# A change to a kernel

A Trainium2 kernel in raw Bass. Each change is traced through the code before it is run; then its result is given, and at the end why.

## The inputs

The reference program's inputs, by name, type and shape:

~~~text
x: float32 [10000, 1024]
src: int32 [12500]
dst: int32 [12500]
L0_gnn_W: float32 [1024, 1024]
L0_gnn_b: float32 [1024]
L0_ffn_ln_g: float32 [1024]
L0_ffn_ln_b: float32 [1024]
L0_ffn_w1: float32 [64, 1024]
L0_ffn_w2: float32 [1024, 64]
~~~

## The kernel

This version passes the check below. Parts that the changes do not touch are left out, as marked.

~~~python
from contextlib import ExitStack
import concourse.bass as bass
from concourse import mybir
from concourse.alu_op_type import AluOpType as ALU
F32, F16, BF16, I32 = mybir.dt.float32, mybir.dt.float16, mybir.dt.bfloat16, mybir.dt.int32
ACT = mybir.ActivationFunctionType
AX = mybir.AxisListType.X
RMAX = bass.bass_isa.ReduceOp.max
P = 128
N, D, H, E = 10000, 1024, 64, 12500
DC = D // P
TILES = -(-N // P)
LAST = TILES - 1
TAIL = N - LAST * P
PAIRS = -(-TILES // 2)
GROUP = 2 * P
EP, EC = 125, 100
assert EP * EC == E
# ... lines 19 to 22 left out
ZS = 0.125
SAMPLE = 8
RANK1 = N * D - 10188799
RANK2 = N * H - 636799
SRANK = RANK1 * SAMPLE * P / N
SLO, SHI = float(round(SRANK * 1.08)), float(round(SRANK * 0.92))
# ... lines 29 to 35 left out
        self.last = isinstance(i, int) and 4 * i + c == LAST
# ... lines 37 to 58 left out
        self.eng, self.sem, self.base, self.n, self.outer = eng, sem, 0, 0, []
    def link(self, ins, alone=False):
        self.n += 1
        ins.then_inc(self.sem, 1)
        if alone:
            wait_alone(self.eng, self.sem, self.base + self.n)
        else:
            self.eng.wait_ge(self.sem, self.base + self.n)
    def enter(self, i, first, per):
        self.outer.append((self.base, self.n, per))
        self.base, self.n = self.base + self.n - first * per + per * i, 0
    def leave(self, turns):
        base, n, per = self.outer.pop()
        assert self.n == per, (self.n, per)
        self.base, self.n = base, n + turns * per
def build(nc, x_in, src_in, dst_in, w_in, b_in, lng_in, lnb_in, w1_in, w2_in, out):
    top = ExitStack()
    def dram(name, shape, dt=F32):
        return nc.dram_tensor(name, shape, dt, kind="Internal").ap()
    x1_dram, h2_dram = dram("x1_rows", (N, D)), dram("h2_rows", (N, D))
    dis_dram = dram("dis_table", (NPAD, 1))
    own_dram = dram("own_table", (NPAD, 1))
    def sb(ctx, name, shape, dt=F32):
        return ctx.enter_context(nc.sbuf_tensor(name, shape, dt))
    def ps(ctx, name, shape, dt=F32):
        return ctx.enter_context(nc.psum_tensor(name, shape, dt))
    def sem(ctx, name):
        return ctx.enter_context(nc.semaphore(name))
    iota = sb(top, "iota", [P, GROUP])
    ones = sb(top, "ones", [P, P])
    ones16 = sb(top, "ones16", [P, P], F16)
    dis8 = sb(top, "dis8", [P, TILES])
    own8 = sb(top, "own8", [P, TILES])
    dout = sb(top, "dout", [P, TILES])
    edge_row = sb(top, "edge_row", [P, PAIRS], I32)
    edge_key = sb(top, "edge_key", [P, PAIRS])
    w1T = sb(top, "w1T", [P, DC, H], BF16)
    w2T = sb(top, "w2T", [P, D], BF16)
    gam = sb(top, "gam", [P, 2])
    flags = sb(top, "flags", [P, 3], I32)
    mag = sb(top, "mag", [P, 1])
    eps_x = sb(top, "eps_x", [P, 1])
    eps_xx = sb(top, "eps_xx", [P, 1])
    amax = sb(top, "amax", [P, 2])
    wsc = sb(top, "wsc", [P, 1])
    kap = sb(top, "kap", [P, 8])
    lay = ExitStack()
    Whi = sb(lay, "Whi", [P, DC, D], F16)
    Wlo = sb(lay, "Wlo", [P, DC, D], F16)
    ident = sb(lay, "ident", [P, P], F16)
    lng = sb(lay, "lng", [P, D])
    lnb = sb(lay, "lnb", [P, D])
    cand = sb(lay, "cand", [P, TILES * 8])
    over = sb(lay, "over", [P, TILES])
    brk = sb(lay, "brk", [P, 2])
    nhigh = sb(lay, "nhigh", [P, 1])
    with ExitStack() as c:
        ei = sb(c, "ei", [EP, 2, EC], I32)
        parts = sb(c, "parts", [EP, 6, EC], I32)
        fl = sb(c, "fl", [EP, 6, EC])
        loop = sb(c, "loop", [EP, EC])
        nonloop = sb(c, "nonloop", [EP, EC])
        group = sb(c, "group", [EP, EC])
        rank = sb(c, "rank", [EP, EC])
        hot_lo = sb(c, "hot_lo", [EP, EC, P], BF16)
        room = sb(c, "room", [EP, EC * 2 * TILES], BF16)
        hot_hi = room[:, :].rearrange("p (c a t) -> p c a t", a=2, t=TILES)
        vals = room[:, 0:EC * 3 * PAIRS].rearrange("p (c a t) -> p c a t", a=3, t=PAIRS)
        hot_g = sb(c, "hot_g", [EP, PAIRS, EC])
        run = sb(c, "run", [EP, PAIRS, EC])
        ends = sb(c, "ends", [EP, 2, PAIRS])
        upper = sb(c, "upper", [EP, EP])
        base = sb(c, "base", [EP, PAIRS])
        small = sb(c, "small", [P, 16])
        smalli = sb(c, "smalli", [P, 4], I32)
        degs = sb(c, "degs", [P, 4, TILES])
        tab = sb(c, "tab", [P, 3, PAIRS])
# ... lines 136 to 141 stand in the diff
        w1q = sb(c, "w1q", [H, D], BF16)
        w2n = sb(c, "w2n", [P, DC, H])
        w2q = sb(c, "w2q", [P, DC, 2, H], BF16)
        junk = sb(c, "junk_prep", [P, D], BF16)
        pw = [ps(c, f"pw{i}", [P, D]) for i in range(2)]
        pdeg = ps(c, "pdeg", [P, 2 * TILES])
        ptab = ps(c, "ptab", [P, 3 * PAIRS])
        pcnt = ps(c, "pcnt", [P, 96])
# ... lines 150 to 165 stand in the diff
        with nc.Block() as block:
            @block.sync
            def _(sp):
                sp.dma_start(ei[:, 0, :], src_in.rearrange("(p c) -> p c", c=EC)).then_inc(s_edges, 16)
                sp.dma_start(ei[:, 1, :], dst_in.rearrange("(p c) -> p c", c=EC)).then_inc(s_edges, 16)
                sp.dma_start(wn[:, :, :], w_in.rearrange("(k p) d -> p k d", p=P)).then_inc(s_w, 16)
                sp.dma_start(bn[:, :], b_in.rearrange("(k p) -> p k", p=P),
                             allow_slow_non_contiguous=True).then_inc(s_w, 16)
                sp.dma_start(w1n[:, :], w1_in).then_inc(s_small, 16)
                sp.dma_start(w2n[:, :, :], w2_in.rearrange("(k p) h -> p k h", p=P)).then_inc(s_small, 16)
                sp.dma_start(lng[:, :], lng_in.partition_broadcast(P)).then_inc(s_small, 16)
                sp.dma_start(lnb[:, :], lnb_in.partition_broadcast(P)).then_inc(s_small, 16)
                sp.wait_ge(s_inv, 2)
                sp.dma_start(dis_dram.rearrange("(t p) a -> p (t a)", p=P), dis8[:, :],
                             allow_slow_non_contiguous=True).then_inc(s_tab, 16)
                sp.dma_start(own_dram.rearrange("(t p) a -> p (t a)", p=P), own8[:, :],
                             allow_slow_non_contiguous=True).then_inc(s_tab, 16)
                sp.wait_ge(s_tab, 32)
                sp.wait_ge(s_small, 64)
            @block.gpsimd
            def _(pool):
                nc.gpsimd.memset(flags[:, :], 0).then_inc(s_const, 1)
                nc.gpsimd.iota(iota[:, :], [[1, GROUP]], base=0, channel_multiplier=0,
                               allow_small_or_imprecise_dtypes=True).then_inc(s_const, 1)
                nc.gpsimd.memset(ones[:, :], 1.0).then_inc(s_const, 1)
                nc.gpsimd.memset(ones16[:, :], 1.0).then_inc(s_const, 1)
                nc.gpsimd.memset(ident[:, :], 0.0).then_inc(s_pool, 1)
                nc.gpsimd.memset(identf[:, :], 0.0).then_inc(s_pool, 1)
                nc.gpsimd.memset(identb[:, :], 0.0).then_inc(s_pool, 1)
                nc.gpsimd.memset(upper[:, :], 1.0).then_inc(s_pool, 1)
                pool.wait_ge(s_pool, 4)
                for m in (ident, identf, identb):
                    nc.gpsimd.affine_select(out=m[:, :], in_=m[:, :], compare_op=ALU.not_equal, fill=1.0, base=0,
                                            pattern=[[-1, P]], channel_multiplier=1).then_inc(s_const, 1)
                nc.gpsimd.affine_select(out=upper[:, :], in_=upper[:, :], compare_op=ALU.is_gt, fill=0.0, base=0,
                                        pattern=[[1, EP]], channel_multiplier=-1).then_inc(s_const, 1)
                nc.gpsimd.memset(mag[:, :], -MAGIC).then_inc(s_const, 1)
                nc.gpsimd.memset(eps_x[:, :], EPS_LN).then_inc(s_const, 1)
# ... lines 204 to 211 stand in the diff
                for k in range(DC):
# ... lines 213 to 219 stand in the diff
                nc.scalar.activation(junk[:, 0:DC * H], w2n[:, :, :].rearrange("p k h -> p (k h)"), ACT.Abs,
                                     accum_out=small[:, 5:6]).then_inc(s_abs, 1)
                act.wait_ge(s_deg, 1)
                act.wait_ge(s_const, 13)
                nc.scalar.activation(degs[:, 0, :], pdeg[:, 0:TILES], ACT.Sqrt, bias=ones[:, 0:1]).then_inc(s_std, 1)
                act.wait_ge(s_sc, 1)
                for d in range(DC):
                    act.wait_ge(s_wt, d + 1)
                    nc.scalar.activation(Whi[:, d, :], pw[d % 2][:, :], ACT.Copy, scale=small[:, 2:3]).then_inc(s_whi, 1)
                act.wait_ge(s_tt, 1)
                nc.scalar.activation(w1T[:, :, :].rearrange("p k h -> p (k h)"), pt[:, 0:DC * H], ACT.Copy).then_inc(s_tc, 1)
                act.wait_ge(s_tt, 2)
                nc.scalar.activation(w2T[:, :], pt[:, :], ACT.Copy).then_inc(s_tc, 1)
# ... lines 233 to 252 stand in the diff
                        pe.wait_ge(s_whi, d - 1)
                        pe.wait_ge(s_wlo, d - 1)
                    for k in range(DC):
# ... lines 256 to 264 stand in the diff
                                            start=True, stop=True, is_transpose=True)
                last.then_inc(s_tt, 1)
                pe.wait_ge(s_tc, 1)
                for k in range(DC):
# ... lines 269 to 274 stand in the diff
                v = nc.vector
                dve.wait_ge(s_edges, 32)
                dve.wait_ge(s_const, 13)
                for n, (a, op, k) in enumerate(((0, ALU.logical_shift_right, 7), (0, ALU.bitwise_and, P - 1),
                                                (0, ALU.logical_shift_right, 8), (0, ALU.bitwise_and, GROUP - 1),
# ... lines 280 to 338 stand in the diff
                st.link(v.reciprocal(degs[:, 1, :], degs[:, 0, :]))
                st.link(v.tensor_tensor(degs[:, 2, :], degs[:, 1, :], degs[:, 1, :], ALU.mult))
                st.link(v.tensor_tensor(degs[:, 2, :], degs[:, 2, :], degs[:, 3, :], ALU.mult))
                st.link(v.tensor_scalar(degs[:, 2, :], degs[:, 2, :], 1.5, ZS, ALU.add, ALU.mult))
                v.tensor_tensor(dis8[:, :], degs[:, 2, :], degs[:, 1, :], ALU.mult).then_inc(s_inv, 1)
                dve.wait_ge(s_inv, 1)
# ... lines 345 to 359 stand in the diff
                for n, (w, q, rows) in enumerate(((w1n[:, :], w1q[:, :], H), (w2n[:, :, :], w2q[:, :, 0, :], P))):
                    st.link(v.tensor_scalar(w, w, small[0:rows, 8 + n:9 + n], MAGIC, ALU.mult, ALU.add))
                    st.link(v.tensor_scalar(w, w, MAGIC - 1.0, MAGIC + 1.0, ALU.max, ALU.min))
                    if n == 0:
                        v.tensor_scalar(q, w, -MAGIC, None, ALU.add).then_inc(s_tq, 1)
# ... lines 365 to 370 stand in the diff
            self.bit = sb(ctx, name + "_bit", [P, 2], I32)
            self.trial = sb(ctx, name + "_trial", [P, width], I32)
            self.less = sb(ctx, name + "_less", [P, width], I32)
            self.cnt = sb(ctx, name + "_count", [P, width], count_dt)
            self.k = sb(ctx, name + "_rank", [P, width])
            self.ones = ones16 if count_dt == F16 else ones
            self.counted, self.summed = sem(ctx, name + "_counted"), sem(ctx, name + "_summed")
        def start(self, st):
            v = nc.vector
            v.memset(self.trial[:, :], 1 << self.top_bit)
            v.memset(self.bit[:, 0:1], 1 << self.top_bit)
            st.link(v.memset(self.bit[:, 1:2], 1 << (self.top_bit - 1)))
        def round(self, dve, st, total, n, count, first=False):
            v = nc.vector
            for j in range(self.w):
                last = count(self.cnt[:, j:j + 1], self.trial[:, j:j + 1].bitcast(F32))
                if j < self.w - 1:
                    st.link(last)
            last.then_inc(self.counted, 1)
            if not first:
                st.link(v.tensor_scalar(self.bit[:, :], self.bit[:, :], 1, None, ALU.logical_shift_right))
            dve.wait_ge(self.summed, n + 1)
            for j in range(self.w):
                last = v.scalar_tensor_tensor(out=self.less[:, j:j + 1], in0=total[:, j:j + 1], scalar=self.k[:, j:j + 1],
                                              in1=self.bit[:, 0:1], op0=ALU.is_lt, op1=ALU.mult)
            st.link(last)
            for j in range(self.w):
                last = v.scalar_tensor_tensor(out=self.trial[:, j:j + 1], in0=self.trial[:, j:j + 1],
                                              scalar=self.less[:, j:j + 1], in1=self.bit[:, 1:2],
                                              op0=ALU.bitwise_xor, op1=ALU.bitwise_or)
            st.link(last)
        def steps(self):
            return self.w + 2
        def rounds(self, dve, st, total, count):
            for n in range(31):
                self.round(dve, st, total, n, count, first=(n == 0))
        def sums(self, pe, total):
            for n in range(31):
                self.sum_up(pe, total, n)
        def sum_up(self, pe, total, n):
            pe.wait_ge(self.counted, n + 1)
            nc.tensor.matmul(total, self.ones[:, :], self.cnt[:, :], start=True, stop=True).then_inc(self.summed, 1)
    with ExitStack() as c:
        xs = sb(c, "xs", [P, 4, D])
        xg = sb(c, "xg", [P, 2, D])
        rowc = sb(c, "rowc", [P, 2], I32)
        dg = sb(c, "dg", [P, 2])
        hit = sb(c, "hit", [P, 2, GROUP], F16)
        z32 = sb(c, "z32", [P, D])
        zg32 = sb(c, "zg32", [P, D])
        zhi, zlo = sb(c, "zhi", [P, 2, D], F16), sb(c, "zlo", [P, 2, D], F16)
        zghi, zglo = sb(c, "zghi", [P, 2, D], F16), sb(c, "zglo", [P, 2, D], F16)
        yhi, ylo = sb(c, "yhi", [P, 2, D], F16), sb(c, "ylo", [P, 2, D], F16)
        x1 = sb(c, "x1", [P, 2, D])
        hs = sb(c, "hs", [P, 4, D])
        vs = sb(c, "vs", [P, 2, D])
        vsam = sb(c, "vsam", [P, SAMPLE, D])
        sam = sb(c, "sam", [P, SAMPLE * 16])
        mask = sb(c, "mask", [P, D])
        top8 = sb(c, "top8", [P, 4, 8])
        junk = sb(c, "junk_layers", [P, D], BF16)
        bst = {n: sb(c, "bst_" + n, [P, 12]) for n in "xge"}
        mv = {n: sb(c, "mv_" + n, [P, 4, 2]) for n in "xge"}
        std = {n: sb(c, "std_" + n, [P, 4]) for n in "xge"}
        rcp = {n: sb(c, "rcp_" + n, [P, 4]) for n in "xge"}
        cf = {n: sb(c, "cf_" + n, [P, 4, 2]) for n in "xge"}
        zT = [ps(c, f"zT{i}", [P, D]) for i in range(2)]
        prod = [ps(c, f"prod{i}", [P, D]) for i in range(2)]
        loaded = [sem(c, f"x_loaded{i}") for i in range(4)]
        gathered = [sem(c, f"neighbours_loaded{i}") for i in range(2)]
        x1_out = [sem(c, f"x1_stored{i}") for i in range(2)]
# ... lines 442 to 446 left out
        S = {n: sem(c, n) for n in names}
        find = Search(c, "sample", 2)
        def steps_over(eng, body, first, lo, hi, last, st=None, per=0, between=None, late=None, late_per=0):
# ... lines 450 to 474 left out
        with nc.Block() as block:
# ... lines 476 to 515 left out
            def _(pool):
                def gather(t):
                    o, j = t.po, t.half
                    after(pool, S["g_low_ready"], j - 1)
                    nc.gpsimd.tensor_copy(rowc[:, o:o + 1], edge_row[:, bass.ds(j, 1)]).then_inc(S["rows_picked"], 1)
# ... lines 521 to 527 left out
                def step(k):
                    f, b = k.plus(2), k.plus(-1)
                    if f.within(0, TILES):
# ... lines 531 to 533 left out
                        nc.gpsimd.tensor_tensor(zlo[:, f.odd, :], z32[:, :], zhi[:, f.odd, :], ALU.subtract)\
                            .then_inc(S["x_low_ready"], 1)
                    e = k.plus(3)
                    if e.odd == 0 and e.within(0, TILES):
# ... lines 538 to 540 left out
                        nc.gpsimd.tensor_tensor(zglo[:, e.po, :], zg32[:, :], zghi[:, e.po, :], ALU.subtract)\
# ... lines 542 to 553 left out
            def _(act):
                def root(n, ready, done, t, cnt, var_scale, eps):
                    act.wait_ge(S[ready], cnt)
                    nc.scalar.activation(std[n][:, t.slot:t.slot + 1], mv[n][:, t.slot, 1:2], ACT.Sqrt,
                                         bias=eps[:, 0:1], scale=var_scale).then_inc(S[done], 1)
                def z_of(n, t, cnt, rows, z, hi, slot, z_free, hi_free):
# ... lines 560 to 562 left out
                    nc.scalar.activation(z[:, :], rows, ACT.Identity, bias=c1, scale=c0).then_inc(S[n + "_z_ready"], 1)
                    after(act, S["turned"], hi_free)
                    nc.scalar.activation(hi[:, slot, :], rows, ACT.Identity, bias=c1, scale=c0).then_inc(S[n + "_high_ready"], 1)
                def step(k, late=False):
# ... lines 567 to 580 left out
                    if b.within(0, TILES):
# ... lines 582 to 584 left out
                        nc.scalar.activation(hs[:, b.slot, :], x1[:, b.odd, :], ACT.Identity, bias=cf["e"][:, b.slot, 1:2],
                                             scale=cf["e"][:, b.slot, 0:1]).then_inc(S["h0_ready"], 1)
                    t = k.plus(-2)
                    if t.within(0, TILES):
# ... lines 589 to 593 left out
                        nc.scalar.activation(v, hs[:, t.slot, :], ACT.Abs).then_inc(S["abs_ready"], 1)
# ... lines 595 to 603 left out
                def count(t, v, before):
                    rows = TAIL if t.last else P
                    after(act, S["layers_act_steps"], before)
                    nc.scalar.activation(junk[0:rows, :], v[0:rows, :], ACT.Sign, bias=nhigh[0:rows, 0:1],
                                         accum_out=over[0:rows, bass.ds(t.t, 1)]).then_inc(S["layers_act_steps"], 1)
# ... lines 609 to 618 left out
            def _(pe):
                def turn_over(t):
# ... lines 621 to 629 left out
                    for d in range(DC):
# ... lines 631 to 637 left out
                def multiply(t, chunks=range(DC)):
# ... lines 639 to 642 left out
                    for d in chunks:
                        dd = slice(d * P, (d + 1) * P)
                        for y, W in ((yhi, Whi), (yhi, Wlo), (ylo, Whi)):
                            for h in range(2):
                                hh = slice(h * 512, (h + 1) * 512)
                                last = nc.tensor.matmul(prod[t.odd][:, hh], y[:, t.odd, dd], W[:, d, hh],
                                                        start=(d == 0 and y is yhi and W is Whi),
                                                        stop=(d == DC - 1 and y is ylo))
                    if d == DC - 1:
# ... lines 652 to 661 left out
                for n in range(DC):
                    find.sum_up(pe, zT[SUMS][:, 0:2], n)
                    multiply(Tile(0, SAMPLE + 3), [n])
                for n in range(DC, SBITS):
# ... lines 666 to 676 left out
            def _(dve):
# ... lines 678 to 683 left out
                def coef(n, s, weight, ready):
# ... lines 685 to 687 left out
                    v.scalar_tensor_tensor(out=cf[n][:, s, 1:2], in0=mv[n][:, s, 0:1], scalar=cf[n][:, s, 0:1], in1=weight,
                                           op0=ALU.mult, op1=ALU.subtract, reverse1=True).then_inc(S[ready], 1)
# ... lines 690 to 695 left out
                def step(k):
# ... lines 697 to 701 left out
                    if edges:
# ... lines 703 to 705 left out
                        v.tensor_scalar(hit[:, e.po, :], iota[:, :], edge_key[:, bass.ds(e.half, 1)], None, ALU.is_equal)\
# ... lines 707 to 722 left out
                    if t.within(0, TILES):
                        dve.wait_ge(S["y_high_ready"], t.t + 1)
                        after(dve, S["multiplied"], t.t - 1)
                        v.tensor_tensor(ylo[:, t.odd, :], zT[t.odd][:, :], yhi[:, t.odd, :], ALU.subtract)\
# ... lines 727 to 742 left out
                def bracket():
# ... lines 744 to 747 left out
                    for n in range(SBITS):
                        find.round(dve, st, zT[SUMS][:, 0:2], n, lambda cnt, thr: v.tensor_scalar(
                            mask[:, 0:SAMPLE * 16], sam[:, :], thr, None, ALU.is_ge, ALU.add, accum_out=cnt), first=(n == 0))
# ... lines 751 to 760 left out
    with ExitStack() as c:
        ei = sb(c, "c_edges", [EP, 2, EC], I32)
        ef = sb(c, "c_edgef", [EP, 2, EC])
        own = sb(c, "c_loop", [EP, EC])
        rel = sb(c, "c_rel", [EP, 2, EC])
        hots = sb(c, "c_hots", [EP, 2, EC, CR], BF16)
# ... lines 767 to 776 left out
        yacc = sb(c, "c_y", [P, DC, CR])
        yh, yl = sb(c, "c_yhi", [P, DC, CR], F16), sb(c, "c_ylo", [P, DC, CR], F16)
        res = sb(c, "c_res", [CR, 2, D])
        pa = ps(c, "c_pa", [CR, CR])
        py = ps(c, "c_py", [P, DC, P])
        pp = ps(c, "c_pp", [CR, D])
        s_in, s_s, s_t, s_st, s_eye = (sem(c, "c_" + n) for n in ("edges_in", "s_in", "t_in", "stored", "eye_ready"))
        s_var, s_root, s_z, s_hot, s_a, s_as, s_y, s_ya, s_yt, s_yb, s_pp, s_res = (sem(c, "c_" + n) for n in (
# ... lines 785 to 787 left out
        with nc.Block() as block:
# ... lines 789 to 791 left out
            def _(sp):
                with crowded(sp):
                    sp.dma_start(ei[:, 0, :], src_in.rearrange("(p c) -> p c", c=EC)).then_inc(s_in, 16)
                    sp.dma_start(ei[:, 1, :], dst_in.rearrange("(p c) -> p c", c=EC)).then_inc(s_in, 16)
# ... lines 796 to 816 left out
            def _(act):
                with crowded(act):
                    with act.Fori(0, CT) as t:
                        with act.Fori(0, CT + 1) as s:
                            act.wait_ge(s_var, t * (CT + 2) + s + 1)
                            nc.scalar.activation(std[:, :], mv[:, 1:2], ACT.Sqrt, bias=eps_x[0:CR, 0:1]).then_inc(s_root, 1)
                        act.wait_ge(s_var, t * (CT + 2) + CT + 2)
                        nc.scalar.activation(std[:, :], mv[:, 1:2], ACT.Sqrt, bias=eps_xx[0:CR, 0:1],
                                             scale=1.0 + EPS_LN).then_inc(s_root, 1)
            @block.tensor
            def _(pe):
                with crowded(pe):
                    pe.wait_ge(s_eye, 2)
                    with pe.Fori(0, CT) as t:
                        with pe.Fori(0, CT) as s:
                            pe.wait_ge(s_hot, t * CT + s + 1)
# ... lines 833 to 837 left out
                            for d in range(DC):
# ... lines 839 to 842 left out
                        for d in range(DC):
# ... lines 844 to 847 left out
                        for d in range(DC):
                            for y, W in ((yh, Whi), (yh, Wlo), (yl, Whi)):
                                for h in range(2):
                                    hh = slice(h * 512, (h + 1) * 512)
                                    last = nc.tensor.matmul(pp[:, hh], y[:, d, :], W[:, d, hh],
                                                            start=(d == 0 and y is yh and W is Whi),
                                                            stop=(d == DC - 1 and y is yl))
                        last.then_inc(s_pp, 1)
            @block.vector
            def _(dve):
# ... lines 858 to 873 left out
                def hot(n):
                    st.link(v.tensor_scalar(rel[:, n, :], ef[:, n, :], off[0:EP, n:n + 1], None, ALU.subtract))
                    return v.tensor_tensor(hots[:, n, :, :], iota[0:EP, 0:CR].unsqueeze(1).broadcast_to([EP, EC, CR]),
                                           rel[:, n, :].unsqueeze(2).broadcast_to([EP, EC, CR]), ALU.is_equal)
                with crowded(dve):
# ... lines 879 to 881 left out
                    st.link(v.tensor_copy(ef[:, :, :], ei[:, :, :]))
                    st.link(v.tensor_tensor(own[:, :], ef[:, 0, :], ef[:, 1, :], ALU.is_equal))
# ... lines 884 to 886 left out
                    with dve.Fori(0, CT) as t:
# ... lines 888 to 891 left out
                        with dve.Fori(0, CT) as s:
# ... lines 893 to 897 left out
                            hot(1).then_inc(s_hot, 1)
# ... lines 899 to 902 left out
                            st.link(v.tensor_scalar(off[:, 1:2], off[:, 1:2], float(CR), None, ALU.add))
# ... lines 904 to 910 left out
                        v.tensor_tensor(yl[:, :, :], yacc[:, :, :], yh[:, :, :], ALU.subtract).then_inc(s_yb, 1)
                        st.link(v.tensor_scalar(wt[:, 1:2], wt[:, 1:2], wsc[0:CR, 0:1], None, ALU.mult))
# ... lines 913 to 918 left out
                        st.link(v.tensor_scalar(off[:, 0:1], off[:, 0:1], float(CR), None, ALU.add))
                        v.tensor_tensor(res[:, 1, :], res[:, 1, :], lnb[0:CR, :], ALU.add).then_inc(s_res, 1)
                    st.leave(CT)
    with ExitStack() as c:
# ... lines 923 to 925 left out
        junk = sb(c, "junk_range", [P, TILES * 8])
        find = Search(c, "range1", 1)
        psum = ps(c, "range1_sums", [P, 8])
        s_part, s_tot = sem(c, "range1_parts_ready"), sem(c, "range1_totals_ready")
        s_dve = sem(c, "range1_dve_steps")
        with nc.Block() as block:
            @block.tensor
            def _(pe):
                pe.wait_ge(s_part, 4)
                nc.tensor.matmul(psum[:, 0:4], ones[:, :], part[:, :], start=True, stop=True).then_inc(s_tot, 1)
                find.sums(pe, psum[:, 4:5])
            @block.vector
            def _(dve):
                v = nc.vector
                st = Steps(dve, s_dve)
                v.tensor_reduce(part[:, 0:1], over[:, :], AX, ALU.add).then_inc(s_part, 1)
                dve.wait_ge(s_part, 1)
                v.tensor_scalar(junk[:, :], cand[:, :], brk[:, 1:2], None, ALU.is_equal, ALU.add,
                                accum_out=part[:, 1:2]).then_inc(s_part, 1)
                dve.wait_ge(s_part, 2)
                v.tensor_scalar(junk[:, :], cand[:, :], brk[:, 0:1], None, ALU.is_ge, ALU.add,
                                accum_out=part[:, 2:3]).then_inc(s_part, 1)
                dve.wait_ge(s_part, 3)
                v.tensor_scalar(junk[:, 0:TILES], cand[:, :].rearrange("p (t k) -> p t k", k=8)[:, :, 7], brk[:, 0:1], None,
                                ALU.is_ge, ALU.add, accum_out=part[:, 3:4]).then_inc(s_part, 1)
                dve.wait_ge(s_tot, 1)
                st.link(v.tensor_copy(tot[:, :], psum[:, 0:4]))
                st.link(v.tensor_tensor(chk[:, 0:1], tot[:, 0:1], tot[:, 1:2], ALU.subtract))
                st.link(v.tensor_scalar(chk[:, 0:1], chk[:, 0:1], float(N * D), 0.5, ALU.add, ALU.mult))
                st.link(v.tensor_scalar(find.k[:, :], chk[:, 0:1], -1.0, float(RANK1), ALU.mult, ALU.add))
# ... lines 956 to 959 left out
                st.link(v.tensor_reduce(flags[:, 1:2], chk[:, 1:5], AX, ALU.max))
                st.link(v.tensor_scalar(find.k[:, :], find.k[:, :], 1.0, None, ALU.max))
                find.start(st)
                find.rounds(dve, st, psum[:, 4:5], lambda cnt, thr: v.tensor_scalar(
                    junk[:, :], cand[:, :], thr, None, ALU.is_ge, ALU.add, accum_out=cnt))
                st.link(v.tensor_copy(amax[:, 0:1], find.trial[:, 0:1].bitcast(F32)))
    with ExitStack() as c:
        hb = sb(c, "f_h2", [P, 2, D])
        junk = sb(c, "f_junk", [P, D])
# ... lines 969 to 973 left out
        with nc.Block() as block:
# ... lines 975 to 991 left out
            def _(dve):
                v = nc.vector
                st = Steps(dve, s_dve)
                with uncovered(dve):
                    find.start(st)
                    st.link(v.memset(find.k[:, :], float(RANK1)))
                    st.link(v.memset(over[:, :], 0.0), alone=True)
                    v.engine_nop().then_inc(s_cnt, 1)
                    def scan(r, first):
                        def count(u, rows, col):
                            st.link(v.scalar_tensor_tensor(out=junk[0:rows, :], in0=hb[0:rows, u, :], scalar=-1.0,
                                                           in1=hb[0:rows, u, :], op0=ALU.mult, op1=ALU.max))
                            v.tensor_scalar(mask[0:rows, :], junk[0:rows, :], find.trial[0:rows, 0:1].bitcast(F32), None,
                                            ALU.is_ge, ALU.add, accum_out=over[0:rows, col]).then_inc(s_cnt, 1)
# ... lines 1006 to 1014 left out
                        find.round(dve, st, psum[:, :], r, lambda cnt, thr: v.tensor_reduce(cnt, over[:, :], AX, ALU.add),
# ... lines 1016 to 1023 left out
    GC = PAIRS * P
    HALF = P // 2
    with ExitStack() as top2:
        G = sb(top2, "G", [P, GC])
        cand2 = sb(top2, "cand2", [P, PAIRS * 16])
        with ExitStack() as c:
# ... lines 1030 to 1035 left out
            w1sum = sb(c, "h_w1sum", [P, H], BF16)
            w1sumf = sb(c, "h_w1sumf", [P, H])
# ... lines 1038 to 1045 left out
            with nc.Block() as block:
# ... lines 1047 to 1078 left out
                def _(pe):
                    def turn(t):
                        pe.wait_ge(s_q, t.t + 1)
                        after(pe, s_qt, t.t - 1)
                        for d in range(DC):
# ... lines 1084 to 1086 left out
                    def hidden(t):
                        pe.wait_ge(s_qt, t.t + 1)
                        after(pe, s_G, t.half - 1)
                        rows = slice(t.odd * H, (t.odd + 1) * H)
                        nc.tensor.matmul(pu[t.po][rows, 0:P], w1sum[:, :], neg[:, :], start=True, stop=False)
                        for d in range(DC):
                            last = nc.tensor.matmul(pu[t.po][rows, 0:P], w1T[:, d, :], qt[:, t.odd, d * P:(d + 1) * P],
                                                    start=False, stop=(d == DC - 1))
# ... lines 1095 to 1104 left out
                def _(act):
                    def gelu(t):
                        rows, n = (H, TAIL) if t.last else (P, P)
# ... lines 1108 to 1112 left out
                        nc.scalar.activation(ga[0:rows, t.po, 0:n], g, ACT.Abs).then_inc(s_A, 1)
                    def step(t):
                        act.wait_ge(s_T, t.t + 1)
                        after(act, s_u, t.t - 1)
                        nc.scalar.activation(qt[:, t.odd, :], pT[t.odd][:, :], ACT.Relu, bias=pos[:, 0:1]).then_inc(s_qt, 1)
# ... lines 1118 to 1125 left out
                def _(dve):
# ... lines 1127 to 1133 left out
                    st.link(v.tensor_reduce(w1sumf[:, :], w1T[:, :, :].rearrange("p k h -> p h k"), AX, ALU.add))
# ... lines 1135 to 1144 left out
                    def largest(t):
                        rows = H if t.last else P
# ... lines 1147 to 1166 left out
        with ExitStack() as c:
            junk = sb(c, "r2_junk", [P, PAIRS * 16], BF16)
# ... lines 1169 to 1171 left out
            s_res, s_chk, s_tot, s_dve = (sem(c, "range2_" + n) for n in ("x1_loaded", "full_chunks", "full_total", "dve_steps"))
            with nc.Block() as block:
# ... lines 1174 to 1179 left out
                def _(pe):
                    find.sums(pe, psum[:, 0:1])
                    pe.wait_ge(s_chk, 1)
                    nc.tensor.matmul(psum[:, 1:2], ones[:, :], chk[:, 0:1], start=True, stop=True).then_inc(s_tot, 1)
                @block.vector
                def _(dve):
# ... lines 1186 to 1188 left out
                    st.link(v.memset(find.k[:, :], float(RANK2)))
                    find.rounds(dve, st, psum[:, 0:1], lambda cnt, thr: v.tensor_scalar(
                        junk[:, :], cand2[:, :], thr, None, ALU.is_ge, ALU.add, accum_out=cnt))
                    st.link(v.tensor_copy(amax[:, 1:2], find.trial[:, 0:1].bitcast(F32)))
                    v.tensor_scalar(junk[:, 0:2 * PAIRS], cand2[:, :].rearrange("p (t k) -> p t k", k=8)[:, :, 7], amax[:, 1:2],
                                    None, ALU.is_ge, ALU.add, accum_out=chk[:, 0:1]).then_inc(s_chk, 1)
                    dve.wait_ge(s_tot, 1)
                    st.link(v.tensor_scalar(flags[:, 2:3], psum[:, 1:2], 0.0, None, ALU.is_gt))
        with ExitStack() as c:
            junk = sb(c, "g_junk", [P, D])
# ... lines 1199 to 1203 left out
            with nc.Block() as block:
# ... lines 1205 to 1211 left out
                def _(dve):
                    v = nc.vector
                    st = Steps(dve, s_dve)
                    with uncovered2(dve):
                        find.start(st)
                        st.link(v.memset(find.k[:, :], float(RANK2)))
                        def scan(n, first):
                            for k in range(GC // D):
                                g = G[:, k * D:(k + 1) * D]
                                st.link(v.scalar_tensor_tensor(out=junk[:, :], in0=g, scalar=-1.0, in1=g,
                                                               op0=ALU.mult, op1=ALU.max))
                                st.link(v.tensor_scalar(hits[:, :], junk[:, :], find.trial[:, 0:1].bitcast(F32), None,
                                                        ALU.is_ge, ALU.add, accum_out=part[:, k:k + 1]))
                            find.round(dve, st, psum[:, :], n, lambda cnt, thr: v.tensor_reduce(cnt, part[:, :], AX, ALU.add),
# ... lines 1226 to 1232 left out
        with ExitStack() as c:
# ... lines 1234 to 1265 left out
            with nc.Block() as block:
# ... lines 1267 to 1289 left out
                def _(pe):
                    def step(j, u):
# ... lines 1292 to 1294 left out
                        rows = slice((u % 2) * H, (u % 2 + 1) * H)
# ... lines 1296 to 1301 left out
                def _(dve):
# ... lines 1303 to 1309 left out
                    def quantise(j, h):
                        pair = pair_of(j, h)
                        last = isinstance(pair, int) and pair == PAIRS - 1
                        rows, n = (H, TAIL) if last else (P, P)
# ... lines 1314 to 1319 left out
                    def step(j, u):
                        if u == 0 and not (isinstance(j, int) and 2 * j + 1 >= PAIRS):
                            quantise(j, 1)
                        if u == 2 and not (isinstance(j, int) and 2 * j + 2 >= PAIRS):
# ... lines 1324 to 1353 left out
~~~

## The check

Each version is built for the chip and then run in the instruction-level simulator with its race detector on. The run must end, and the outputs must be finite and agree with the reference within bounds. A version can fail by a data race, a semaphore race, a deadlock, NaN or inf, wrong values, a read of memory that it has not written, or a refusal by the build. The simulator fills memory that was never written with NaN and refuses most reads of bytes that still belong to an earlier tile. The race detector takes semaphore waits and drains, with what follows from them, as order. Queue order serves between TensorE's matmuls and transposes, except in the row-tile case below; on another engine it does not order a compute instruction's write after an earlier compute instruction's read, whatever the distance. It also counts as data races, when nothing orders them, two engines on one PSUM bank and 32-partition quadrant, reads included; two matmuls from different row tiles of one tiling mode into one bank and quadrant; and two Pool instructions in which different Q7 cores both read or both write the same 16 partitions, the cores being counted from each operand's start partition. A wait on an engine's compute instruction covers its earlier compute instructions. Most reads of SBUF or PSUM bytes last written under another tensor's name are refused, padding included.

## Change 1, to the kernel above

~~~diff
--- before.py
+++ after.py
@@ -136,6 +136,7 @@
         wn = sb(c, "wn", [P, DC, D])
         bn = sb(c, "bn", [P, DC])
         wsum = sb(c, "wsum", [P, DC])
+        wabs = sb(c, "wabs", [P, 2, DC])
         identf = sb(c, "identf", [P, P])
         identb = sb(c, "identb", [P, P], BF16)
         w1n = sb(c, "w1n", [H, D])
@@ -150,16 +151,17 @@
         pt = ps(c, "pt", [P, D], BF16)
         s_edges, s_w, s_small, s_tab = (sem(c, n) for n in ("edges_in", "w_in", "weights_in", "tables_out"))
         s_const = sem(c, "constants_ready")
-        s_hot, s_deg = sem(c, "degree_hots_ready"), sem(c, "degrees_counted")
+        s_hot, s_hh, s_deg = sem(c, "degree_low_hots_ready"), sem(c, "degree_high_hots_ready"), sem(c, "degrees_counted")
         s_std, s_inv = sem(c, "degree_roots_ready"), sem(c, "degree_tables_ready")
         s_tot, s_off = sem(c, "group_counts_ready"), sem(c, "group_offsets_ready")
         s_val, s_slots = sem(c, "table_hots_ready"), sem(c, "table_filled")
-        s_rs, s_wp = sem(c, "w_row_sums_ready"), sem(c, "w_shifted")
+        s_rs, s_sh, s_wp = sem(c, "w_row_sums_ready"), sem(c, "w_shifts_ready"), sem(c, "w_shifted")
         s_mx, s_armx = sem(c, "w_row_max_ready"), sem(c, "w_max_ready")
         s_sc = sem(c, "w_scale_ready")
         s_wt, s_whi, s_wlo = sem(c, "w_turned"), sem(c, "w_high_ready"), sem(c, "w_low_ready")
         s_abs, s_gs, s_tq, s_tt = (sem(c, n) for n in ("ffn_abs_sums", "ffn_sums_ready", "ternary_ready", "ternary_turned"))
         s_tc = sem(c, "ternary_copied")
+        s_parts, s_grp, s_rank = sem(c, "node_parts_ready"), sem(c, "group_hots_ready"), sem(c, "ranks_ready")
         s_dve = sem(c, "prepare_dve_steps")
         s_pool = sem(c, "prepare_pool_steps")
         s_act = sem(c, "prepare_act_steps")
@@ -204,8 +206,18 @@
                 nc.gpsimd.memset(eps_xx[:, :], EPS_LN * EPS_LN).then_inc(s_const, 1)
                 nc.gpsimd.memset(cand[:, :], 0.0).then_inc(s_const, 1)
                 nc.gpsimd.memset(over[:, :], 0.0).then_inc(s_const, 1)
+                pool.wait_ge(s_hh, 1)
+                pool.wait_ge(s_parts, 2)
+                nc.gpsimd.tensor_tensor(hot_hi[:, :, 1, :], hot_hi[:, :, 0, :],
+                                        loop[:, :].unsqueeze(2).broadcast_to([EP, EC, TILES]), ALU.mult).then_inc(s_hh, 1)
                 pool.wait_ge(s_mx, 1)
                 nc.gpsimd.partition_all_reduce(small[:, 1:2], small[:, 0:1], P, RMAX).then_inc(s_armx, 1)
+                pool.wait_ge(s_deg, 1)
+                hgc = hot_g[:, :, :].rearrange("p t c -> p c t")
+                pool.wait_ge(s_grp, 1)
+                for n, m in ((0, 4), (1, 5)):
+                    nc.gpsimd.tensor_tensor(vals[:, :, n, :], hgc, fl[:, m, :].unsqueeze(2).broadcast_to([EP, EC, PAIRS]),
+                                            ALU.mult).then_inc(s_val, 1)
             @block.scalar
             def _(act):
                 act.wait_ge(s_w, 32)
@@ -213,7 +225,13 @@
                     if k:
                         act.wait_ge(s_rs, k)
                     nc.scalar.activation(junk[:, :], wn[:, k, :], ACT.Copy, accum_out=wsum[:, k:k + 1]).then_inc(s_rs, 1)
-                act.wait_ge(s_rs, DC)
+                for k in range(DC):
+                    act.wait_ge(s_rs, DC + k)
+                    nc.scalar.activation(junk[:, :], wn[:, k, :], ACT.Abs, accum_out=wabs[:, 0, k:k + 1]).then_inc(s_rs, 1)
+                act.wait_ge(s_rs, 2 * DC)
+                act.wait_ge(s_sh, 1)
+                for k in range(DC):
+                    nc.scalar.activation(wn[:, k, :], wn[:, k, :], ACT.Identity, bias=wsum[:, k:k + 1]).then_inc(s_wp, 1)
                 act.wait_ge(s_small, 64)
                 nc.scalar.activation(junk[0:H, :], w1n[:, :], ACT.Abs, accum_out=small[0:H, 4:5]).then_inc(s_abs, 1)
                 act.wait_ge(s_abs, 1)
@@ -233,20 +251,20 @@
             @block.tensor
             def _(pe):
                 pe.wait_ge(s_const, 13)
-                pe.wait_ge(s_hot, 3)
+                pe.wait_ge(s_tot, 1)
+                nc.tensor.matmul(pcnt[0:EP, 0:PAIRS], upper[:, :], ends[:, 1, :], start=True, stop=True)
+                nc.tensor.matmul(pcnt[:, 48:48 + PAIRS], ones[0:EP, :], ends[:, 1, :],
+                                 start=True, stop=True).then_inc(s_off, 1)
+                pe.wait_ge(s_hot, 1)
+                pe.wait_ge(s_hh, 2)
                 for e in range(EC):
                     last = nc.tensor.matmul(pdeg[:, :], hot_lo[:, e, :], hot_hi[:, e, :, :].rearrange("p a t -> p (a t)"),
                                             start=(e == 0), stop=(e == EC - 1))
                 last.then_inc(s_deg, 1)
-                pe.wait_ge(s_tot, 1)
-                nc.tensor.matmul(pcnt[0:EP, 0:PAIRS], upper[:, :], ends[:, 1, :], start=True, stop=True)
-                nc.tensor.matmul(pcnt[:, 48:48 + PAIRS], ones[0:EP, :], ends[:, 1, :],
-                                 start=True, stop=True).then_inc(s_off, 1)
-                pe.wait_ge(s_val, 4)
-                for e in range(EC):
-                    last = nc.tensor.matmul(ptab[:, :], hot_lo[:, e, :], vals[:, e, :, :].rearrange("p a t -> p (a t)"),
-                                            start=(e == 0), stop=(e == EC - 1))
-                last.then_inc(s_slots, 1)
+                pe.wait_ge(s_abs, 2)
+                pe.wait_ge(s_rank, 2)
+                nc.tensor.matmul(pcnt[:, 90:91], ones[0:H, :], small[0:H, 4:5], start=True, stop=True)
+                nc.tensor.matmul(pcnt[:, 91:92], ones[:, :], small[:, 5:6], start=True, stop=True).then_inc(s_gs, 1)
                 pe.wait_ge(s_wp, DC)
                 for d in range(DC):
                     if d >= 2:
@@ -256,9 +274,6 @@
                         last = nc.tensor.matmul(pw[d % 2][:, k * P:(k + 1) * P], wn[:, k, d * P:(d + 1) * P], identf[:, :],
                                                 start=True, stop=True, is_transpose=True)
                     last.then_inc(s_wt, 1)
-                pe.wait_ge(s_abs, 2)
-                nc.tensor.matmul(pcnt[:, 90:91], ones[0:H, :], small[0:H, 4:5], start=True, stop=True)
-                nc.tensor.matmul(pcnt[:, 91:92], ones[:, :], small[:, 5:6], start=True, stop=True).then_inc(s_gs, 1)
                 pe.wait_ge(s_tq, 2)
                 for k in range(DC):
                     last = nc.tensor.matmul(pt[:, k * H:(k + 1) * H], w1q[:, k * P:(k + 1) * P], identb[0:H, 0:H],
@@ -269,6 +284,11 @@
                     last = nc.tensor.matmul(pt[:, k * P:(k + 1) * P], w2q[:, k, :, :].rearrange("p a h -> p (a h)"),
                                             identb[:, :], start=True, stop=True, is_transpose=True)
                 last.then_inc(s_tt, 1)
+                pe.wait_ge(s_val, 4)
+                for e in range(EC):
+                    last = nc.tensor.matmul(ptab[:, :], hot_lo[:, e, :], vals[:, e, :, :].rearrange("p a t -> p (a t)"),
+                                            start=(e == 0), stop=(e == EC - 1))
+                last.then_inc(s_slots, 1)
             @block.vector
             def _(dve):
                 st = Steps(dve, s_dve)
@@ -280,59 +300,56 @@
                                                 (1, ALU.logical_shift_right, 7), (1, ALU.bitwise_and, P - 1))):
                     last = v.tensor_scalar(parts[:, n, :], ei[:, a, :], k, None, op)
                 st.link(last)
-                st.link(v.tensor_copy(fl[:, :, :], parts[:, :, :]))
-                st.link(v.tensor_tensor(loop[:, :], ei[:, 0, :], ei[:, 1, :], ALU.is_equal))
-                v.tensor_tensor(hot_lo[:, :, :], iota[0:EP, 0:P].unsqueeze(1).broadcast_to([EP, EC, P]),
-                                fl[:, 1, :].unsqueeze(2).broadcast_to([EP, EC, P]), ALU.is_equal).then_inc(s_hot, 1)
-                v.tensor_tensor(hot_hi[:, :, 0, :], iota[0:EP, 0:TILES].unsqueeze(1).broadcast_to([EP, EC, TILES]),
-                                fl[:, 0, :].unsqueeze(2).broadcast_to([EP, EC, TILES]), ALU.is_equal).then_inc(s_hot, 1)
-                dve.wait_ge(s_hot, 2)
-                v.tensor_tensor(hot_hi[:, :, 1, :], hot_hi[:, :, 0, :],
-                                loop[:, :].unsqueeze(2).broadcast_to([EP, EC, TILES]), ALU.mult).then_inc(s_hot, 1)
+                v.tensor_copy(fl[:, :, :], parts[:, :, :]).then_inc(s_parts, 1)
+                dve.wait_ge(s_parts, 1)
+                v.tensor_tensor(loop[:, :], ei[:, 0, :], ei[:, 1, :], ALU.is_equal).then_inc(s_parts, 1)
+                dve.wait_ge(s_parts, 2)
                 st.link(v.tensor_scalar(nonloop[:, :], loop[:, :], -1.0, 1.0, ALU.mult, ALU.add))
                 st.link(v.scalar_tensor_tensor(out=group[:, :], in0=fl[:, 2, :], scalar=1.0, in1=nonloop[:, :],
                                                op0=ALU.add, op1=ALU.mult))
                 st.link(v.tensor_scalar(group[:, :], group[:, :], -1.0, None, ALU.add))
-                st.link(v.tensor_tensor(hot_g[:, :, :], iota[0:EP, 0:PAIRS].unsqueeze(2).broadcast_to([EP, PAIRS, EC]),
-                                        group[:, :].unsqueeze(1).broadcast_to([EP, PAIRS, EC]), ALU.is_equal))
+                v.tensor_tensor(hot_g[:, :, :], iota[0:EP, 0:PAIRS].unsqueeze(2).broadcast_to([EP, PAIRS, EC]),
+                                group[:, :].unsqueeze(1).broadcast_to([EP, PAIRS, EC]), ALU.is_equal).then_inc(s_grp, 1)
+                dve.wait_ge(s_grp, 1)
                 hg = hot_g[:, :, :].rearrange("p t c -> p (t c)")
                 st.link(v.tensor_tensor_scan(run[:, :, :].rearrange("p t c -> p (t c)"), hg, hg, 0.0, ALU.add, ALU.max))
                 st.link(v.memset(ends[:, 0, 0:1], 0.0))
                 st.link(v.tensor_copy(ends[:, 0, 1:PAIRS], run[:, 0:PAIRS - 1, EC - 1]))
                 st.link(v.tensor_tensor(ends[:, 1, :], run[:, :, EC - 1], ends[:, 0, :], ALU.subtract))
                 v.engine_nop().then_inc(s_tot, 1)
-                dve.wait_ge(s_rs, DC)
+                v.tensor_tensor(hot_hi[:, :, 0, :], iota[0:EP, 0:TILES].unsqueeze(1).broadcast_to([EP, EC, TILES]),
+                                fl[:, 0, :].unsqueeze(2).broadcast_to([EP, EC, TILES]), ALU.is_equal).then_inc(s_hh, 1)
+                v.tensor_tensor(hot_lo[:, :, :], iota[0:EP, 0:P].unsqueeze(1).broadcast_to([EP, EC, P]),
+                                fl[:, 1, :].unsqueeze(2).broadcast_to([EP, EC, P]), ALU.is_equal).then_inc(s_hot, 1)
+                dve.wait_ge(s_rs, 2 * DC)
                 st.link(v.tensor_tensor(wsum[:, :], bn[:, :], wsum[:, :], ALU.subtract))
-                st.link(v.tensor_scalar(wsum[:, :], wsum[:, :], 1.0 / D, None, ALU.mult))
-                for k in range(DC):
-                    v.tensor_scalar(wn[:, k, :], wn[:, k, :], wsum[:, k:k + 1], None, ALU.add).then_inc(s_wp, 1)
-                dve.wait_ge(s_wp, DC)
-                v.tensor_reduce(small[:, 0:1], wn[:, :, :], mybir.AxisListType.XY, ALU.max,
-                                apply_absolute_value=True).then_inc(s_mx, 1)
+                v.tensor_scalar(wsum[:, :], wsum[:, :], 1.0 / D, None, ALU.mult).then_inc(s_sh, 1)
+                dve.wait_ge(s_sh, 1)
+                st.link(v.scalar_tensor_tensor(out=wabs[:, 1, :], in0=wsum[:, :], scalar=-1.0, in1=wsum[:, :],
+                                               op0=ALU.mult, op1=ALU.max))
+                st.link(v.tensor_tensor(wabs[:, 0, :], wabs[:, 0, :], wabs[:, 1, :], ALU.add))
+                v.tensor_reduce(small[:, 0:1], wabs[:, 0, :], AX, ALU.max).then_inc(s_mx, 1)
                 dve.wait_ge(s_off, 1)
                 st.link(v.scalar_tensor_tensor(out=base[:, :], in0=pcnt[0:EP, 0:PAIRS], scalar=-1.0, in1=ends[:, 0, :],
                                                op0=ALU.add, op1=ALU.subtract))
                 st.link(v.tensor_tensor(run[:, :, :], run[:, :, :], base[:, :].unsqueeze(2).broadcast_to([EP, PAIRS, EC]), ALU.add))
                 st.link(v.tensor_tensor(run[:, :, :], run[:, :, :], hot_g[:, :, :], ALU.mult))
-                st.link(v.tensor_reduce(rank[:, :], run[:, :, :].rearrange("p t c -> p c t"), AX, ALU.add))
-                st.link(v.tensor_reduce(small[:, 6:7], pcnt[:, 48:48 + PAIRS], AX, ALU.max))
+                v.tensor_reduce(rank[:, :], run[:, :, :].rearrange("p t c -> p c t"), AX, ALU.add).then_inc(s_rank, 1)
+                v.tensor_reduce(small[:, 6:7], pcnt[:, 48:48 + PAIRS], AX, ALU.max).then_inc(s_rank, 1)
+                dve.wait_ge(s_rank, 2)
                 st.link(v.tensor_scalar(flags[:, 0:1], small[:, 6:7], float(P), None, ALU.is_gt))
                 dve.wait_ge(s_deg, 1)
                 v.tensor_tensor(hot_lo[:, :, :], iota[0:EP, 0:P].unsqueeze(1).broadcast_to([EP, EC, P]),
                                 rank[:, :].unsqueeze(2).broadcast_to([EP, EC, P]), ALU.is_equal).then_inc(s_val, 1)
-                hgc = hot_g[:, :, :].rearrange("p t c -> p c t")
-                for n, m in ((0, 4), (1, 5)):
-                    v.tensor_tensor(vals[:, :, n, :], hgc, fl[:, m, :].unsqueeze(2).broadcast_to([EP, EC, PAIRS]),
-                                    ALU.mult).then_inc(s_val, 1)
                 st.link(v.tensor_scalar(group[:, :], fl[:, 3, :], 1.0, None, ALU.add))
-                v.tensor_tensor(vals[:, :, 2, :], hgc, group[:, :].unsqueeze(2).broadcast_to([EP, EC, PAIRS]),
-                                ALU.mult).then_inc(s_val, 1)
+                v.tensor_tensor(vals[:, :, 2, :], hot_g[:, :, :].rearrange("p t c -> p c t"),
+                                group[:, :].unsqueeze(2).broadcast_to([EP, EC, PAIRS]), ALU.mult).then_inc(s_val, 1)
                 dve.wait_ge(s_armx, 1)
                 st.link(v.tensor_scalar(smalli[:, 0:1], small[:, 1:2].bitcast(I32), 0x7F800000, None, ALU.bitwise_and))
                 st.link(v.tensor_scalar(small[:, 3:4], smalli[:, 0:1].bitcast(F32), 2.0 ** -60, None, ALU.max))
                 st.link(v.reciprocal(small[:, 2:3], small[:, 3:4]))
-                st.link(v.tensor_scalar(small[:, 2:3], small[:, 2:3], 2.0 ** 13, None, ALU.mult))
-                v.tensor_scalar(wsc[:, :], small[:, 3:4], 2.0 ** -13 / ZS / ZS, None, ALU.mult).then_inc(s_sc, 1)
+                st.link(v.tensor_scalar(small[:, 2:3], small[:, 2:3], 2.0 ** 14, None, ALU.mult))
+                v.tensor_scalar(wsc[:, :], small[:, 3:4], 2.0 ** -14 / ZS / ZS, None, ALU.mult).then_inc(s_sc, 1)
                 dve.wait_ge(s_std, 1)
                 dve.wait_ge(s_sc, 1)
                 st.link(v.tensor_scalar(degs[:, 3, :], pdeg[:, 0:TILES], 1.0, -0.5, ALU.add, ALU.mult))
@@ -345,15 +362,6 @@
                 st.link(v.tensor_scalar(dout[:, :], dis8[:, :], wsc[:, 0:1], None, ALU.mult))
                 v.scalar_tensor_tensor(out=own8[:, :], in0=pdeg[:, TILES:2 * TILES], scalar=1.0, in1=dis8[:, :],
                                        op0=ALU.add, op1=ALU.mult).then_inc(s_inv, 1)
-                for d in range(DC):
-                    dve.wait_ge(s_whi, d + 1)
-                    v.scalar_tensor_tensor(out=Wlo[:, d, :], in0=pw[d % 2][:, :], scalar=small[:, 2:3], in1=Whi[:, d, :],
-                                           op0=ALU.mult, op1=ALU.subtract).then_inc(s_wlo, 1)
-                dve.wait_ge(s_slots, 1)
-                st.link(v.tensor_copy(tab[:, :, :].rearrange("p a t -> p (a t)"), ptab[:, :]))
-                st.link(v.scalar_tensor_tensor(out=edge_row[:, :], in0=tab[:, 0, :], scalar=float(P), in1=tab[:, 1, :],
-                                               op0=ALU.mult, op1=ALU.add))
-                st.link(v.tensor_scalar(edge_key[:, :], tab[:, 2, :], -1.0, None, ALU.add))
                 dve.wait_ge(s_gs, 1)
                 st.link(v.tensor_scalar(gam[:, :], pcnt[:, 90:92], 1.0 / (H * D), EPS_Q, ALU.mult, ALU.add))
                 st.link(v.reciprocal(small[:, 8:10], gam[:, :]))
@@ -365,6 +373,15 @@
                     else:
                         st.link(v.tensor_scalar(q, w, -MAGIC, None, ALU.add))
                 v.tensor_copy(w2q[:, :, 1, :], w2q[:, :, 0, :]).then_inc(s_tq, 1)
+                for d in range(DC):
+                    dve.wait_ge(s_whi, d + 1)
+                    v.scalar_tensor_tensor(out=Wlo[:, d, :], in0=pw[d % 2][:, :], scalar=small[:, 2:3], in1=Whi[:, d, :],
+                                           op0=ALU.mult, op1=ALU.subtract).then_inc(s_wlo, 1)
+                dve.wait_ge(s_slots, 1)
+                st.link(v.tensor_copy(tab[:, :, :].rearrange("p a t -> p (a t)"), ptab[:, :]))
+                st.link(v.scalar_tensor_tensor(out=edge_row[:, :], in0=tab[:, 0, :], scalar=float(P), in1=tab[:, 1, :],
+                                               op0=ALU.mult, op1=ALU.add))
+                st.link(v.tensor_scalar(edge_key[:, :], tab[:, 2, :], -1.0, None, ALU.add))
     class Search:
         def __init__(self, ctx, name, width, top_bit=30, count_dt=F16):
             self.w, self.top_bit = width, top_bit
~~~

### Trace

1. Diff, in order.
 - `wabs` [P,2,DC] F32 is added, 64 bytes per partition.
 - Semaphores `s_hh`, `s_sh`, `s_parts`, `s_grp` and `s_rank` are added.
 - Pool takes over `hot_hi[:, :, 1, :]` and `vals` planes 0 and 1.
 - ACT adds Abs row sums into `wabs[:, 0, k]` and takes over the in-place shift of `wn`.
 - PE issues the group counts first, then degrees, FFN sums (`pcnt` 90:92), W transposes, ternary transposes, and `ptab` last.
 - DVE makes the group hots before the degree hots and builds a bound in place of the max. The factors become 2^14 and 2^-14. The `Wlo` and table parts move to the end.

2. Space and banks. Prep holds approximately: lay 43 KiB, top 7 KiB, `wn` 32, `room` 31, `hot_lo` 25, `hot_g` and `run` 31, the rest about 25. That is near 194 KiB against about 208 usable, and 64 bytes do not matter. In PSUM, `pw` takes four banks and `pt` one. Do `pdeg`, `ptab` and `pcnt` share a bank? In the passing version ACT's Sqrt reads `pdeg` after `s_deg` while PE may write `pcnt`, with no order between them. A shared bank would be a collision there, so `pdeg` and `pcnt` lie apart, and likely `ptab` too, eight banks in all.

3. Node parts. DVE writes `fl` (`s_parts` 1), waits, then writes `loop` (`s_parts` 2) and waits 2. Pool waits `s_hh` 1 and `s_parts` 2 before it reads `hot_hi` plane 0 and `loop`. Can `s_hh` 1 be met by the wrong increment? Pool's own increment comes after that wait, so only DVE's counts. Value 2 means both planes are done. PE waits `s_hot` 1 and `s_hh` 2, which covers all three degree operands. The operands are SBUF only, so Pool can access them, and all start at partition 0, so every Q7 core stays on its own partitions.

4. `room` aliasing. `vals` overlays `hot_hi` under the same tensor name. Pool waits `s_deg` 1 before its `vals` writes. That count follows all 100 degree matmuls, which follow `s_hh` 2, so Pool's earlier write and read are also complete. DVE waits `s_deg` before `hot_lo` and `vals` plane 2. Do Pool and DVE collide in `vals`? For edge column 0 with PAIRS = 40, planes 0 and 1 are elements 0 to 79 and plane 2 is 80 to 119. Column 99 starts at 11880 and divides the same way, below 15800. The bytes are disjoint. Both engines only read `hot_g` then: Pool is ordered by `s_grp` 1, and DVE's `run` product writes `run` alone. `fl` is not rewritten.

5. `s_val` gets two increments from DVE and two from Pool. The only wait is 4, the full total, so no choice of increments can satisfy it early. Rewriting `group` follows the hot read, closed by `dve.wait_ge(s_grp, 1)`.

6. ACT row sums. Trip k=0 of the Abs loop waits `s_rs` 8, k=4 waits 12, k=7 waits 15; each wait covers the previous writer of `junk`. The next wait is 16. DVE also waits `2 * DC` = 16 before reading either sum, then rewrites `wsum` with a link and `s_sh`. ACT waits `s_sh` 1, then shifts the eight `wn` slices, each in place element by element. The slices are disjoint, and all earlier reads completed at 16. DVE no longer touches `wn`; PE waits `s_wp` 8. `bn` is covered because ACT waited `s_w` 32 before the increments DVE waits for.

7. Bound. `wabs[:, 1]` is |shift|, linked; the sum is linked; the reduce writes `small[:, 0:1]` with `s_mx`. Pool waits for that. Is it a valid maximum? |w + shift| ≤ row sum of |w| + |shift|, so yes. The bound divided by its power of two is below 2, so scaled entries stay below 2^15 and fit fp16.

8. Does the looser bound lose precision? A row sum over 1024 entries exceeds the largest entry by a few hundred, so typical scaled entries are in the tens. The high half leaves about 2^-6, and the low half then rounds at about 2^-17 or finer, near 2^-22 relative, as before. Even the fp16 subnormal spacing of 2^-24 is negligible against tens. `wsc` carries 2^-14, matching 2^14; its printed uses in `dout` and `wt` follow it.

9. Ranks and `pcnt`. DVE reads columns 0:40 for `base` and links, then writes `rank` (`s_rank` 1), and reads 48:88 into `small[:, 6:7]` (`s_rank` 2). PE writes 90:92 only after `s_rank` 2 and `s_abs` 2, so that bank has no concurrent reader. DVE waits 2 before reading `small` 6 and before `hot_lo` reads `rank`. It reads 90:92 after `s_gs`. Pool's write of `small` 1 and DVE's of 6 touch different bytes.

10. Cycles. PE needs `s_tot`, which DVE gives before `wait_ge(s_rs, 16)`. DVE's `s_off` comes from PE's first matmuls. `s_gs` needs ACT's `s_abs`, which needs only `s_sh`. DVE's `s_armx` needs Pool, which by then has needed only `s_hh`, `s_parts` and `s_mx`. DVE then needs `s_std`, from ACT after `s_deg`. ACT waits `s_sc`, already given before DVE waits `s_std`.

11. W loop. PE at d=2 waits `s_whi` 1 and `s_wlo` 1; DVE reaches `Wlo` after the ternary work, which needs only `s_gs`, given before the transposes. At d=7 PE waits 6 and 6, and the parity bank is free of both readers. At a middle trip DVE reads `pw[d % 2]` after ACT's read of it. Next PE has `s_tq` 2, then `s_tt` 1, ACT's `s_tc` 1 after all eight `Whi`, `s_tt` 2, `s_val` 4 and `s_slots`. DVE waits for `s_slots` last. No cycle forms.

12. Moved ternary code. DVE overwrites `w1n` and `w2n` after `s_gs`, which follows `s_abs` 2 and thus both ACT reads; ACT had waited `s_small` 64. The Sqrt reader of `pdeg` finishes at `s_std` before DVE reads that bank, and PE has ended its `pdeg` writes at `s_deg`.

13. Forecast: no fault stands. The riskiest new access is Pool's `vals` write over the `hot_hi` bytes beside DVE's plane 2; `pool.wait_ge(s_deg, 1)` and disjoint planes close it. A small doubt stays over numerical margins with the new scale.

Verdict before the run: it passes the check (chance of passing: 90 in 100).

### Result

The version passed the check.

## Why change 1 passed

A near version failed with a data race:

~~~text
PsumBankConflict: PSUM bank conflict (core 0): PE WRITE(pcnt) and the earlier DVE READ(pcnt) both use PSUM bank 6, partitions 0-31, and nothing orders them: the earlier instruction is DVE instruction #29 and engine PE is only synchronized with DVE instructions through #21.
Prior Instruction I-531 : DVE TensorReduce out=[dt.float32@small_set+6:[[16, 128], [1, 1]]] in=[dt.float32@pcnt_set+48:[[96, 128], [1, 40]]] op=AluOpType.max axis=AxisListType.X  update:S[prepare_dve_steps]++1
[cut]
~~~

From that version to this one:

~~~diff
--- before.py
+++ after.py
@@ -263,4 +263,5 @@
                 last.then_inc(s_deg, 1)
                 pe.wait_ge(s_abs, 2)
+                pe.wait_ge(s_rank, 2)
                 nc.tensor.matmul(pcnt[:, 90:91], ones[0:H, :], small[0:H, 4:5], start=True, stop=True)
                 nc.tensor.matmul(pcnt[:, 91:92], ones[:, :], small[:, 5:6], start=True, stop=True).then_inc(s_gs, 1)
@@ -335,7 +336,7 @@
                 st.link(v.tensor_tensor(run[:, :, :], run[:, :, :], hot_g[:, :, :], ALU.mult))
                 v.tensor_reduce(rank[:, :], run[:, :, :].rearrange("p t c -> p c t"), AX, ALU.add).then_inc(s_rank, 1)
-                st.link(v.tensor_reduce(small[:, 6:7], pcnt[:, 48:48 + PAIRS], AX, ALU.max))
+                v.tensor_reduce(small[:, 6:7], pcnt[:, 48:48 + PAIRS], AX, ALU.max).then_inc(s_rank, 1)
+                dve.wait_ge(s_rank, 2)
                 st.link(v.tensor_scalar(flags[:, 0:1], small[:, 6:7], float(P), None, ALU.is_gt))
-                dve.wait_ge(s_rank, 1)
                 dve.wait_ge(s_deg, 1)
                 v.tensor_tensor(hot_lo[:, :, :], iota[0:EP, 0:P].unsqueeze(1).broadcast_to([EP, EC, P]),
~~~

The easiest place to break was the bank that holds `pcnt`. DVE reads `pcnt[:, 48:48 + PAIRS]`, columns 48 to 87. The change moves PE's FFN sums, which write columns 90 and 91, ahead of the W transposes. Disjoint columns do not help: the Trainium skill's PSUM page and the check both count two engines on one bank and quadrant as a conflict, reads included.

In the kernel before the change, PE reached these matmuls only after `pe.wait_ge(s_val, 4)` and the `s_wlo` waits. In that kernel DVE gives all of those counts, and gives them after the reduce. The move takes the matmuls out from behind both. `s_abs` comes from ACT and says nothing of the reduce, and `s_off` precedes it.

Here the reduce increments `s_rank` as its second count, and `pe.wait_ge(s_rank, 2)` stands before both matmuls. The earlier read of `pcnt` for `base` is covered too.

The near version lacked that PE wait and tied the reduce only to `prepare_dve_steps`, on which PE never waits. Its message names exactly this pair: DVE's max TensorReduce I-531, instruction #29, against a PE write of `pcnt` in bank 6, with PE synchronized only through DVE #21.

On a chip. No chip run of this version is shown, and a pass in the simulator leaves that open.

The trace in hindsight. The forecast was right. Step 9 decided it: PE writes 90:92 "only after `s_rank` 2 and `s_abs` 2", so no reader of that bank is concurrent. Step 10 has two false phrases, neither of which alters its result. "which needs only `s_sh`" is wrong: ACT also waits `s_rs` and `s_small` 64 before the `s_abs` increments. Pool "has needed only `s_hh`, `s_parts` and `s_mx`" is wrong: it also waited `s_pool` 4. Step 2 put the small PSUM tensors in separate banks by arguing from the passing version. Step 8 guessed the spread of the weights; the pass settles that doubt for the check's inputs only.

To carry over. When TensorE matmuls are moved earlier, list the waits they used to stand behind, and check that some remaining wait still covers every other engine's read of the same PSUM bank and quadrant, even at other columns.
